# Ordering of the node-block loads into the three-place x_in ring on the sync queue

A Trainium2 kernel in raw Bass, reviewed for correctness before it was run.

## The reference

~~~python
import numpy as np
import jax
import jax.numpy as jnp
def _softmax(x, axis=-1):
    return jax.nn.softmax(x, axis=axis)
def _gelu(x):
    return jax.nn.gelu(x, approximate=True)
def _silu(x):
    return jax.nn.silu(x)
def _sigmoid(x):
    return jax.nn.sigmoid(x)
def _layernorm(x, axis=-1, eps=1e-05):
    m = jnp.mean(x, axis=axis, keepdims=True)
    v = jnp.var(x, axis=axis, keepdims=True)
    return (x - m) / jnp.sqrt(v + eps)
def _scatter_add(tgt, idx, src, axis=0):
    return tgt.at[idx].add(src)
def _segment_sum(src, seg, n):
    return jax.ops.segment_sum(src, seg, n)
kernel_name = 'mk_gnn_resnorm_d1_gnn_r64_3a7596'
def setup_inputs(seed: int=0):
    np.random.seed(seed)
    _w = jnp.asarray
    def _rec_inputs():
        import jax
        import jax.numpy as jnp
        _gk = jax.random.key(seed)
        x = -0.0005121 + 1.001 * jax.random.normal(jax.random.fold_in(_gk, 1), (100000, 32), jnp.float32)
        _s = jax.random.randint(jax.random.fold_in(_gk, 2), (12500,), 0, 100000, jnp.int32)
        _d = jax.random.randint(jax.random.fold_in(_gk, 3), (12500,), 0, 100000, jnp.int32)
        _loop = jnp.arange(100000, dtype=jnp.int32)
        src = jnp.concatenate([_s, _d, _loop])
        dst = jnp.concatenate([_d, _s, _loop])
        _o = jnp.argsort(dst, stable=True)
        src = src[_o]
        dst = dst[_o]
        edge_attr_4 = 0.000398945 + 1.00003 * jax.random.normal(jax.random.fold_in(_gk, 11), (1700000, 4), jnp.float32)
        return (x, src, dst, edge_attr_4)
    x, src, dst, edge_attr_4 = _rec_inputs()
    def _L0_gnn_setup():
        import jax, jax.numpy as jnp
        import numpy as np
        N_NODES = 100000
        N_EDGES = 25000
        IN_DIM = 32
        HID = 64
        OUT_DIM = 32
        EDGE_DIM = 4
        key = jax.random.key(seed)
        ks = jax.random.split(key, 12)
        x = jax.random.normal(ks[0], (N_NODES, IN_DIM), dtype=jnp.float32)
        edge_index = jax.random.randint(ks[1], (2, N_EDGES), 0, N_NODES, dtype=jnp.int32)
        edge_attr = jax.random.normal(ks[2], (N_EDGES, EDGE_DIM), dtype=jnp.float32)
        def lin(k, fan_in, fan_out):
            kw, kb = jax.random.split(k)
            bound = 1.0 / np.sqrt(fan_in)
            W = jax.random.uniform(kw, (fan_in, fan_out), minval=-bound, maxval=bound, dtype=jnp.float32)
            b = jax.random.uniform(kb, (fan_out,), minval=-bound, maxval=bound, dtype=jnp.float32)
            return (W, b)
        W1, b1 = lin(ks[3], 2 * IN_DIM, HID)
        W2, b2 = lin(ks[4], HID, 2 * HID)
        W3, b3 = lin(ks[5], 2 * HID, HID)
        W4, b4 = lin(ks[6], HID, OUT_DIM)
        return {'x': x, 'edge_index': edge_index, 'edge_attr': edge_attr, 'W1': W1, 'b1': b1, 'W2': W2, 'b2': b2, 'W3': W3, 'b3': b3, 'W4': W4, 'b4': b4}
    _L0_gnn_all = _L0_gnn_setup()
    _L0_gnn_in = {k: v for k, v in _L0_gnn_all.items() if k in ('W1', 'b1', 'W2', 'b2', 'W3', 'b3', 'W4', 'b4')}
    del _L0_gnn_all
    return {'x': x, 'src': src, 'dst': dst, 'edge_attr_4': edge_attr_4, 'L0_gnn_W1': _L0_gnn_in['W1'], 'L0_gnn_b1': _L0_gnn_in['b1'], 'L0_gnn_W2': _L0_gnn_in['W2'], 'L0_gnn_b2': _L0_gnn_in['b2'], 'L0_gnn_W3': _L0_gnn_in['W3'], 'L0_gnn_b3': _L0_gnn_in['b3'], 'L0_gnn_W4': _L0_gnn_in['W4'], 'L0_gnn_b4': _L0_gnn_in['b4']}
def reference(x, src, dst, edge_attr_4, L0_gnn_W1, L0_gnn_b1, L0_gnn_W2, L0_gnn_b2, L0_gnn_W3, L0_gnn_b3, L0_gnn_W4, L0_gnn_b4):
    import jax
    import jax.numpy as jnp
    def _L0_gnn_ref(x, edge_index, edge_attr, W1, b1, W2, b2, W3, b3, W4, b4):
        import jax, jax.numpy as jnp
        import numpy as np
        N_NODES = 100000
        N_EDGES = 25000
        IN_DIM = 32
        HID = 64
        OUT_DIM = 32
        EDGE_DIM = 4
        j_idx = edge_index[0]
        i_idx = edge_index[1]
        x_j = x[j_idx]
        x_i = x[i_idx]
        msg = jnp.concatenate([x_i, x_j - x_i], axis=-1)
        h = jax.nn.relu(msg @ W1 + b1)
        h = jax.nn.relu(h @ W2 + b2)
        h = jax.nn.relu(h @ W3 + b3)
        m = h @ W4 + b4
        s = jax.ops.segment_sum(m, i_idx, num_segments=N_NODES)
        cnt = jax.ops.segment_sum(jnp.ones((m.shape[0],), m.dtype), i_idx, num_segments=N_NODES)
        return s / jnp.maximum(cnt, 1.0)[:, None]
    edge_index = jnp.stack([src, dst])
    x = _layernorm(x + _L0_gnn_ref(x, edge_index, edge_attr_4, L0_gnn_W1, L0_gnn_b1, L0_gnn_W2, L0_gnn_b2, L0_gnn_W3, L0_gnn_b3, L0_gnn_W4, L0_gnn_b4), axis=-1)
    return x
_drawn_inputs = setup_inputs
def setup_inputs(seed=0):
    import zlib
    import numpy as np
    out = dict(_drawn_inputs(seed))
    spreads = {}
    factors = {'L0_gnn_W1': 3.404, 'L0_gnn_b1': 8.0, 'L0_gnn_W2': 2.729, 'L0_gnn_b2': 4.996}
    for name, (base, spread) in spreads.items():
        noise = np.random.default_rng([zlib.crc32(name.encode()), seed]).standard_normal(out[name].shape)
        drawn = base * np.exp(spread * noise) if base else spread * noise
        out[name] = jnp.asarray(drawn.astype(out[name].dtype))
    for name, factor in factors.items():
        out[name] = (out[name] * factor).astype(out[name].dtype)
    return out
~~~

## The kernel before

This version passed the check below.

Parts that the change does not touch are left out, as marked.

~~~python
import concourse.bass as bass
from concourse import mybir
from contextlib import ExitStack
F32 = mybir.dt.float32
I32 = mybir.dt.int32
ALU = mybir.AluOpType
ACT = mybir.ActivationFunctionType
AX = mybir.AxisListType
P = 128
EPS = 1e-5
NOWHERE = 1 << 20
SRC_BITS = 17
TOP = 8
def wait(eng, sem, value):
    if isinstance(value, int) and value <= 0:
        return
    eng.wait_ge(sem, value)
class Count:
    def __init__(self, eng, sem):
        self.eng, self.sem, self.n = eng, sem, 0
        self.built = 0
    def up(self, instruction):
# ... lines 23 to 25 left out
    def settle(self):
        wait(self.eng, self.sem, self.n)
def gnn_program(nc, x, src, dst, W1, b1, W2, b2, W3, b3, W4, b4, out):
    N, D = x.shape
    E = src.shape[0]
    H1, H2, H3 = W1.shape[1], W2.shape[1], W3.shape[1]
    ROW = D + 1
    assert (2 * D, H1, H2, H3, W4.shape[1]) == (64, 64, 128, 64, 32) and N < 1 << SRC_BITS
    EDGE_COLS = -(-E // P)
    LAST_COLS = E - (P - 1) * EDGE_COLS
    SLOTS = 240
    BATCHES = SLOTS // TOP
    CHAIN_STEPS = 4 * (10 + 12) + 6 * 2
    MERGE_STEPS = 2 + 5
    LAST_STEPS = 4 * 2
    LAST_RING = 4
    TABLE_PARTS = 6
    TURN_MARKS, TILE_MARKS = 4 * 3, 4
    KEY_TOP = 2048 + EDGE_COLS
    NPP = 16
    BLOCK = P * NPP
    FULL = N // BLOCK
    REST = (N - FULL * BLOCK) // NPP
    BLOCKS = FULL + 1
    assert 0 < REST < P and (N - FULL * BLOCK) % NPP == 0 and FULL % LAST_RING == 0
    HALF_TURN = "ABABXABX"
    HALF_LEN, HALF_BLOCKS, HALF_TILES = len(HALF_TURN), 3, 5
    PATTERN = HALF_TURN * 2
    LEN = len(PATTERN)
    TURNS = BATCHES // 4
    UNITS = PATTERN * TURNS + HALF_TURN + "AB" * (BLOCKS - HALF_BLOCKS * (2 * TURNS + 1))
    assert BATCHES == 4 * TURNS + 2 and UNITS.count("A") == BLOCKS and UNITS.count("X") == BATCHES
    RING = HALF_BLOCKS
    TILE_OF = [sum(k != "B" for k in UNITS[:u + 1]) - 1 for u in range(len(UNITS))]
    NUMBER_OF = [UNITS[:u + 1].count("X" if UNITS[u] == "X" else "A") - 1 for u in range(len(UNITS))]
    TILE_OF_BLOCK = [TILE_OF[u] for u in range(len(UNITS)) if UNITS[u] == "A"]
    FREE_AT = [max([v + 1 for v in range(len(UNITS)) if TILE_OF[v] == TILE_OF[u] - 2], default=0)
               for u in range(len(UNITS))]
    PER_TURN = {"unit": LEN, "tile": 2 * HALF_TILES, "A": 2 * HALF_BLOCKS, "X": 4}
# ... lines 65 to 73 left out
        return at(turn, pos, TILE_OF, PER_TURN["tile"])
    def number_of(turn, pos):
        return at(turn, pos, NUMBER_OF, PER_TURN["X" if kind(turn, pos) == "X" else "A"])
    def place_of(turn, pos, numbers, ring):
        return numbers[turn * LEN + pos if isinstance(turn, int) else LEN + pos] % ring
    def run_steps(eng, step, prologue):
        prologue()
        for pos in range(LEN):
            step(0, pos)
        with eng.Fori(1, TURNS) as turn:
            for pos in range(LEN):
                step(turn, pos)
        for pos in range(len(UNITS) - TURNS * LEN + 3):
            step(TURNS, pos)
    table = nc.dram_tensor("sums_of_messages", (N, ROW), F32).ap()
    x_centred = nc.dram_tensor("x_less_its_mean", (N, D), F32).ap()
    xc_blocks = x_centred[0:FULL * BLOCK, :].rearrange("(b p c) f -> b p (c f)", p=P, c=NPP)
    xc_rest = x_centred[FULL * BLOCK:N, :].rearrange("(p c) f -> p (c f)", c=NPP)
    x_blocks = x[0:FULL * BLOCK, :].rearrange("(b p c) f -> b p (c f)", p=P, c=NPP)
    x_rest = x[FULL * BLOCK:N, :].rearrange("(p c) f -> p (c f)", c=NPP)
    out_blocks = out[0:FULL * BLOCK, :].rearrange("(b p c) f -> b p (c f)", p=P, c=NPP)
    out_rest = out[FULL * BLOCK:N, :].rearrange("(p c) f -> p (c f)", c=NPP)
    table_blocks = table[0:FULL * BLOCK, :].rearrange("(b p c) f -> b p (c f)", p=P, c=NPP)
    table_rest = table[FULL * BLOCK:N, :].rearrange("(p c) f -> p (c f)", c=NPP)
    with ExitStack() as ctx:
        def sb(name, shape, dt=F32):
            return ctx.enter_context(nc.sbuf_tensor(name, shape, dt))
        def sem(name):
            return ctx.enter_context(nc.semaphore(name))
        src_sb = sb("src_sb", [P, EDGE_COLS], I32)
        dst_sb = sb("dst_sb", [P, EDGE_COLS], I32)
        nxt_sb = sb("nxt_sb", [P, EDGE_COLS], I32)
        key = sb("key", [P, EDGE_COLS], I32)
        key_f = key[:, :].bitcast(F32)
        work_a = sb("work_a", [P, EDGE_COLS])
        work_b = sb("work_b", [P, EDGE_COLS])
        extra = sb("extra", [P, EDGE_COLS])
        countdown = sb("countdown", [P, EDGE_COLS], I32)
        self_msg = sb("self_msg", [P, BLOCKS, NPP * D])
        ident = sb("ident", [P, P])
        ones = sb("ones", [P, P])
        before = sb("before", [P, P])
        earlier = sb("earlier", [P, P])
        w1_pair = sb("w1_pair", [P, P])
        w1_self = sb("w1_self", [P, P])
        w2_twice = sb("w2_twice", [P, P])
        w3_sb = sb("w3_sb", [P, H3])
        w4_pair = sb("w4_pair", [P, 2 * D])
        w4_sum = sb("w4_sum", [P, 2])
        w4_mean = sb("w4_mean", [P, 2])
        b1_sb = sb("b1_sb", [P, 1])
        b2_sb = sb("b2_sb", [P, 1])
        b3_sb = sb("b3_sb", [P, 1])
        base_row = sb("base_row", [P, ROW])
        base_tile = sb("base_tile", [P, NPP, ROW])
        stats = sb("stats", [P, 3])
        largest_fall = sb("largest_fall", [P, 1])
        extras_in_row = sb("extras_in_row", [P, 1])
        checks = sb("checks", [P, 3])
        flag_f = sb("flag_f", [P, 1])
        flag = sb("flag", [P, 1], I32)
        row_start = sb("row_start", [P, 1])
        node_base = sb("node_base", [P, 1])
        minus_slot = sb("minus_slot", [P, SLOTS])
        slot_base = sb("slot_base", [P, SLOTS])
        top = sb("top", [P, TOP])
        top_bits = top[:, :].bitcast(I32)
        mark = sb("mark", [P, 1])
        pool_mark = sb("pool_mark", [P, 1])
        key_count = sb("key_count", [P, TOP], I32)
        found = sb("found", [P, TOP])
        slot_dst = sb("slot_dst", [P, TOP])
        dst_of_slot = sb("dst_of_slot", [P, SLOTS + 2])
        src_index = sb("src_index", [P, 4, TOP], I32)
        dst_index = sb("dst_index", [P, 4, TOP], I32)
        out_index = sb("out_index", [P, 4, TOP], I32)
        gathered = sb("gathered", [P, 4, TOP, 2 * D])
        x_in = sb("x_in", [P, RING, NPP * D])
        x_mid = sb("x_mid", [P, RING, NPP * D])
        x_sum = sb("x_sum", [P, NPP])
        x_mean = sb("x_mean", [P, NPP])
        xT = sb("xT", [P, 2, 512])
        h1 = sb("h1", [P, 2, 512])
        h2 = sb("h2", [P, 2, 2, 512])
        h3 = sb("h3", [P, 2, 512])
        msg = sb("msg", [P, ROW, TOP + 1])
        same_run = sb("same_run", [P, ROW, TOP + 1])
        run_sum = sb("run_sum", [P, ROW, TOP + 1])
        first_part = sb("first_part", [P, ROW, TOP])
        first_add = sb("first_add", [P, ROW])
        first_sum = sb("first_sum", [P, ROW])
        is_first = sb("is_first", [P, TOP])
        run_end = sb("run_end", [P, TOP])
        not_first = sb("not_first", [P, TOP])
        rows_out = sb("rows_out", [P, 4, TOP, ROW])
        merge_dst = sb("merge_dst", [P, 1])
        merge_index = sb("merge_index", [P, 1], I32)
        merge_out = sb("merge_out", [P, 1], I32)
        merge_src = sb("merge_src", [P, 1], I32)
        dst_diag = sb("dst_diag", [P, P])
        equal = sb("equal", [P, P])
        equal_earlier = sb("equal_earlier", [P, P])
        repeats = sb("repeats", [P, 1])
        shifted = sb("shifted", [P, 1])
        first_of = sb("first_of", [P, 1])
        table_rows = sb("table_rows", [P, ROW])
        new_rows = sb("new_rows", [P, ROW])
        tile_msg = sb("tile_msg", [P, ROW])
        tile_x = sb("tile_x", [P, 4 * D])
        x_last = sb("x_last", [P, LAST_RING, NPP, D])
        sums = sb("sums", [P, LAST_RING, NPP, ROW])
        y = h2[:, :, :, :].rearrange("p a b n -> p (a b n)").rearrange("p (i c f) -> p i c f", i=LAST_RING, f=D)
        result = gathered[:, :, :, :].rearrange("p i s f -> p (i s f)").rearrange("p (i c f) -> p i c f", i=LAST_RING, f=D)
        square = xT[:, :, :].rearrange("p i (c f) -> p i c f", f=D)
        def small(tile, place):
            return tile[:, place * LAST_RING * NPP:(place + 1) * LAST_RING * NPP].rearrange("p (i c) -> p i c", c=NPP)
        counts, share, square_sum, std = small(work_a, 0), small(work_a, 1), small(work_a, 2), small(work_a, 3)
        rstd = work_a[:, 4 * LAST_RING * NPP:4 * LAST_RING * NPP + NPP]
        eps = sb("eps", [P, 1])
        def bank(name):
            return ctx.enter_context(nc.psum_tensor(name, [P, 512], F32))
        t_ps = [bank("t_ps0"), bank("t_ps1")]
        h1_ps, h2a_ps, h2b_ps, h3_ps = bank("h1_ps"), bank("h2a_ps"), bank("h2b_ps"), bank("h3_ps")
        self_ps, extra_ps = bank("self_ps"), bank("extra_ps")
        h2_ps = [h2a_ps, h2b_ps]
        pads_set = sem("pads_set")
        edges_in = sem("edges_in")
        zeros_set = sem("zeros_set")
        dve_set = sem("dve_set")
        weights_in = sem("weights_in")
        consts_set = sem("consts_set")
        pool_steps = sem("pool_steps")
        pool_marks = sem("pool_marks")
        dve_steps = sem("dve_steps")
        dve_last_steps = sem("dve_last_steps")
        stats_ready = sem("stats_ready")
        totals_ready = sem("totals_ready")
        flag_ready = sem("flag_ready")
        table_started = sem("table_started")
        base_ready = sem("base_ready")
        w4_ready = sem("w4_ready")
        x_loaded = [sem(f"x_loaded{i}") for i in range(RING)]
        slots_found = sem("slots_found")
        batch_gathered = [sem(f"batch_gathered{i}") for i in range(4)]
        difference_ready = sem("difference_ready")
        transposed = sem("transposed")
        xT_ready = sem("xT_ready")
        h1_done, h1_ready = sem("h1_done"), sem("h1_ready")
        h2_done, h2_ready = sem("h2_done"), sem("h2_ready")
        h3_done, h3_ready = sem("h3_done"), sem("h3_ready")
        msg_done = sem("msg_done")
        self_stored = sem("self_stored")
        extras_taken = sem("extras_taken")
        rows_ready = sem("rows_ready")
        rows_stored = [sem(f"rows_stored{i}") for i in range(4)]
        merge_asked = sem("merge_asked")
        diag_ready = sem("diag_ready")
        dst_spread = sem("dst_spread")
        equal_ready = sem("equal_ready")
        merged = sem("merged")
        merge_gathered = sem("merge_gathered")
        merge_rows_ready = sem("merge_rows_ready")
        merge_stored = sem("merge_stored")
        tile_gathered = sem("tile_gathered")
        tile_diff = sem("tile_diff")
        tile_pe = sem("tile_pe")
        tile_act = sem("tile_act")
        tile_msg_ready = sem("tile_msg_ready")
        table_done = sem("table_done")
        self_done = sem("self_done")
        last_loaded = [sem(f"last_loaded{i}") for i in range(LAST_RING)]
        share_ready = sem("share_ready")
        mean_added = sem("mean_added")
        mean_ready = sem("mean_ready")
        y_ready = sem("y_ready")
        square_ready = sem("square_ready")
        square_summed = sem("square_summed")
        std_ready = sem("std_ready")
        result_ready = sem("result_ready")
        result_stored = [sem(f"result_stored{i}") for i in range(LAST_RING)]
        centred_made = sem("centred_made")
        centred_stored = [sem(f"centred_stored{i}") for i in range(RING)]
        WEIGHT_LOADS = 18
        EDGE_LOADS = 9
        SPLIT = (P - 1) // 16 * 16
        def take_way(eng):
            eng.wait_ge(flag_ready, 1)
            return eng.value_load(flag[0:1, 0:1], min_val=0, max_val=1)
        block = ctx.enter_context(nc.Block())
        @block.sync
        def _(sp):
            sp.wait_ge(pads_set, 3)
            for tile, flat, n in ((dst_sb, dst, E), (nxt_sb, dst[1:E], E - 1), (src_sb, src, E)):
                for lo, hi in ((0, SPLIT), (SPLIT, P - 1)):
                    sp.dma_start(tile[lo:hi, :], flat[lo * EDGE_COLS:hi * EDGE_COLS].rearrange(
                        "(p c) -> p c", c=EDGE_COLS)).then_inc(edges_in, 16)
                cols = n - (P - 1) * EDGE_COLS
                sp.dma_start(tile[P - 1:P, 0:cols], flat[(P - 1) * EDGE_COLS:n].rearrange(
                    "(p c) -> p c", p=1)).then_inc(edges_in, 16)
            def load_block(b, ring, tiles, rest=False):
                wait(sp, centred_made, b - RING + 1)
                wait(sp, transposed, tiles)
                if rest:
                    sp.dma_start(x_in[0:REST, ring, :], x_rest).then_inc(x_loaded[ring], 16)
                else:
                    sp.dma_start(x_in[:, ring, :], x_blocks[b]).then_inc(x_loaded[ring], 16)
            def store_block(b, ring):
                wait(sp, centred_made, b + 1)
                sp.dma_start(xc_blocks[b], x_mid[:, ring, :]).then_inc(centred_stored[ring], 16)
            def start_table(part):
                n = FULL // TABLE_PARTS
                sp.dma_start(table_blocks[part * n:(part + 1) * n].rearrange("b p n -> p b n"),
                             base_tile[:, :, :].rearrange("p c f -> p (c f)").unsqueeze(1).to_broadcast([P, n, NPP * ROW])
                             ).then_inc(table_started, 16)
            def rest_of_blocks(tiles):
                load_block(FULL, FULL % RING, tiles, rest=True)
                for b in range(FULL - RING, FULL):
                    store_block(b, b % RING)
                wait(sp, centred_made, BLOCKS)
                sp.dma_start(xc_rest, x_mid[0:REST, FULL % RING, :]).then_inc(centred_stored[FULL % RING], 16)
            for b in range(RING):
                load_block(b, b, 0)
            way = take_way(sp)
            sp.wait_ge(base_ready, 1)
            sp.dma_start(table_rest, base_tile[0:REST, :, :].rearrange("p c f -> p (c f)")).then_inc(table_started, 16)
            with sp.If(way == 1):
                for b in range(RING, RING + TABLE_PARTS):
                    start_table(b - RING)
                    store_block(b - RING, b % RING)
                    load_block(b, b % RING, TILE_OF_BLOCK[b - RING] + 1)
                with sp.Fori(1 + TABLE_PARTS // RING, FULL // RING) as half:
                    for r in range(RING):
                        store_block((half - 1) * RING + r, r)
                        load_block(half * RING + r, r, (half - 1) * HALF_TILES + TILE_OF_BLOCK[r] + 1)
                rest_of_blocks(TILE_OF_BLOCK[FULL - RING] + 1)
            with sp.If(way == 0):
                for part in range(TABLE_PARTS):
                    start_table(part)
                with sp.Fori(1, FULL // RING) as half:
                    for r in range(RING):
                        store_block((half - 1) * RING + r, r)
                        load_block(half * RING + r, r, 0)
                rest_of_blocks(0)
            for ring in range(RING):
                sp.wait_ge(centred_stored[ring], 16 * len(range(ring, BLOCKS, RING)))
            sp.wait_ge(table_done, 1)
            def load_last(b, i, rest=False):
                wait(sp, y_ready, b - LAST_RING + 1)
                if rest:
                    sp.dma_start(sums[0:REST, i, :, :], table_rest).then_inc(last_loaded[i], 16)
                    sp.dma_start(x_last[0:REST, i, :, :], xc_rest).then_inc(last_loaded[i], 16)
                else:
                    sp.dma_start(sums[:, i, :, :], table_blocks[b]).then_inc(last_loaded[i], 16)
                    sp.dma_start(x_last[:, i, :, :], xc_blocks[b]).then_inc(last_loaded[i], 16)
            for i in range(LAST_RING):
                load_last(i, i)
            with sp.Fori(1, FULL // LAST_RING) as turn:
                for i in range(LAST_RING):
                    load_last(turn * LAST_RING + i, i)
            load_last(FULL, 0, rest=True)
        @block.scalar
        def _(act):
            act.wait_ge(zeros_set, 5)
            act.wait_ge(dve_set, 9)
            def column(v):
                return v.rearrange("(n a) -> n a", a=1)
            loads = []
            for h in (0, 1):
                loads += [(w1_pair[64 * h:64 * h + 64, 64 * h:64 * h + 64], W1),
                          (w2_twice[64 * h:64 * h + 64, :], W2),
                          (w4_pair[64 * h:64 * h + 64, D * h:D * h + D], W4),
                          (b1_sb[64 * h:64 * h + 64, :], column(b1)),
                          (b3_sb[64 * h:64 * h + 64, :], column(b3))]
            for q in range(4):
                loads.append((w1_self[D * q:D * q + D, 64 * (q % 2):64 * (q % 2) + 64], W1[0:D, :]))
            loads += [(w3_sb[:, :], W3), (b2_sb[:, :], column(b2)),
                      (base_row[:, 0:D], b4.rearrange("(a n) -> a n", a=1).to_broadcast([P, D]))]
            assert len(loads) == WEIGHT_LOADS - 1
            for place, what in loads:
                act.dma_start(place, what).then_inc(weights_in, 16)
            way = take_way(act)
            with act.If(way == 1):
                act.wait_ge(weights_in, 16 * (WEIGHT_LOADS - 1))
                def act_step(turn, pos):
                    u = turn * LEN + pos
                    if exists(turn, pos + 1) and kind(turn, pos + 1) != "B":
                        par = place_of(turn, pos + 1, TILE_OF, 2)
                        act.wait_ge(transposed, tile_of(turn, pos + 1) + 1)
                        wait(act, h1_done, at(turn, pos + 1, FREE_AT, LEN))
                        act.activation(xT[:, par, :], t_ps[par][:, :], ACT.Copy).then_inc(xT_ready, 1)
                    if exists(turn, pos):
                        act.wait_ge(h1_done, u + 1)
                        wait(act, h2_done, (u - 1) * 2)
                        act.activation(h1[:, pos % 2, :], h1_ps[:, :], ACT.Relu, bias=b1_sb[:, 0:1]).then_inc(h1_ready, 1)
                    if exists(turn, pos - 1):
                        for j in range(2):
                            act.wait_ge(h2_done, (u - 1) * 2 + j + 1)
                            wait(act, h3_done, (u - 2) * 2)
                            act.activation(h2[:, (pos - 1) % 2, j, :], h2_ps[j][:, :], ACT.Relu,
                                           bias=b2_sb[:, 0:1]).then_inc(h2_ready, 1)
                    if exists(turn, pos - 2):
                        act.wait_ge(h3_done, (u - 1) * 2)
                        wait(act, msg_done, u - 3)
                        act.activation(h3[:, (pos - 2) % 2, :], h3_ps[:, :], ACT.Relu, bias=b3_sb[:, 0:1]).then_inc(h3_ready, 1)
                    if exists(turn, pos - 3) and kind(turn, pos - 3) != "X":
                        half = "AB".index(kind(turn, pos - 3))
                        act.wait_ge(msg_done, u - 2)
                        place = self_msg[:, bass.ds(number_of(turn, pos - 3), 1), :].rearrange(
                            "p b (k h n) -> p (b k) h n", k=4, h=2)
                        act.activation(place[:, :, half, :], self_ps[:, 0:256].rearrange("p (k n) -> p k n", k=4),
                                       ACT.Copy).then_inc(self_stored, 1)
                def first_tile():
                    act.wait_ge(transposed, 1)
                    act.activation(xT[:, 0, :], t_ps[0][:, :], ACT.Copy).then_inc(xT_ready, 1)
                run_steps(act, act_step, first_tile)
                act.drain().then_inc(self_done, 1)
            with act.If(way == 0):
                act.wait_ge(weights_in, 16 * (WEIGHT_LOADS - 1))
                def act_tile(t):
                    act.wait_ge(tile_pe, t * 7 + 1)
                    act.activation(xT[:, 0, 0:P], t_ps[0][:, 0:P], ACT.Copy).then_inc(tile_act, 1)
                    act.wait_ge(tile_pe, t * 7 + 2)
                    act.activation(h1[:, 0, 0:P], h1_ps[:, 0:P], ACT.Relu, bias=b1_sb[:, 0:1]).then_inc(tile_act, 1)
                    for j in range(2):
                        act.wait_ge(tile_pe, t * 7 + 3 + j)
                        act.activation(h2[:, 0, j, 0:P], h2_ps[j][:, 0:P], ACT.Relu, bias=b2_sb[:, 0:1]).then_inc(tile_act, 1)
                    act.wait_ge(tile_pe, t * 7 + 6)
                    act.activation(h3[:, 0, 0:P], h3_ps[:, 0:P], ACT.Relu, bias=b3_sb[:, 0:1]).then_inc(tile_act, 1)
                act_tile(0)
                with act.Fori(1, EDGE_COLS) as t:
                    act_tile(t)
            def act_last(b, i):
                if not isinstance(b, int) or b < BLOCKS:
                    act.wait_ge(y_ready, b + 1)
                    wait(act, square_summed, b - 1)
                    act.activation(square[:, i % 2, :, :], y[:, i, :, :], ACT.Square).then_inc(square_ready, 1)
                if not isinstance(b, int) or 1 <= b <= BLOCKS:
                    j = (i - 1) % LAST_RING
                    act.wait_ge(square_summed, b)
                    wait(act, result_ready, b - LAST_RING)
                    act.activation(std[:, j, :], square_sum[:, j, :], ACT.Sqrt, bias=eps[:, 0:1],
                                   scale=1.0 / D).then_inc(std_ready, 1)
                if not isinstance(b, int) or 2 <= b:
                    j = (i - 2) % LAST_RING
                    act.wait_ge(result_ready, b - 1)
                    if isinstance(b, int) and b - 2 == FULL:
                        act.dma_start(out_rest, result[0:REST, j, :, :]).then_inc(result_stored[j], 16)
                    else:
                        act.dma_start(out_blocks[b - 2], result[:, j, :, :]).then_inc(result_stored[j], 16)
            for b in range(LAST_RING):
                act_last(b, b)
            with act.Fori(1, FULL // LAST_RING) as turn:
                for i in range(LAST_RING):
                    act_last(turn * LAST_RING + i, i)
            for b in range(FULL, BLOCKS + 2):
                act_last(b, b % LAST_RING)
            for i in range(LAST_RING):
                act.wait_ge(result_stored[i], 16 * len(range(i, BLOCKS, LAST_RING)))
        @block.tensor
        def _(pe):
            pe.wait_ge(consts_set, 4)
            pe.wait_ge(stats_ready, 1)
            pe.matmul(extra_ps[:, 0:3], ones[:, :], stats[:, :], start=True, stop=True)
            pe.matmul(extra_ps[:, 4:5], before[:, :], extras_in_row[:, :], start=True, stop=True).then_inc(totals_ready, 1)
            def merge(number):
                pe.wait_ge(diag_ready, number)
                pe.matmul(t_ps[1][:, 0:P], ones[:, :], dst_diag[:, :], start=True, stop=True).then_inc(dst_spread, 1)
                pe.wait_ge(equal_ready, number)
            way = take_way(pe)
            with pe.If(way == 1):
                pe.wait_ge(weights_in, 16 * (WEIGHT_LOADS - 1))
                pe.wait_ge(w4_ready, 2)
                def transposes(turn, pos):
                    par = place_of(turn, pos, TILE_OF, 2)
                    wait(pe, xT_ready, tile_of(turn, pos) - 1)
                    if kind(turn, pos) == "X":
                        buf = place_of(turn, pos, NUMBER_OF, 4)
                        pe.wait_ge(difference_ready, number_of(turn, pos) + 1)
                        tile = gathered[:, buf, :, :].rearrange("p s f -> p (s f)")
                    else:
                        ring = place_of(turn, pos, NUMBER_OF, RING)
                        rounds = at(turn, pos, [n // RING for n in NUMBER_OF], 2)
                        pe.wait_ge(x_loaded[ring], rounds * 16 + 16)
                        tile = x_in[:, ring, :]
                    for j in range(4):
                        last = pe.transpose(t_ps[par][:, j * P:(j + 1) * P], tile[:, j * P:(j + 1) * P], ident[:, :])
                    last.then_inc(transposed, 1)
                def pe_step(turn, pos):
                    u = turn * LEN + pos
                    if exists(turn, pos + 1) and kind(turn, pos + 1) != "B":
                        transposes(turn, pos + 1)
                    if exists(turn, pos):
                        k, par = kind(turn, pos), place_of(turn, pos, TILE_OF, 2)
                        pe.wait_ge(xT_ready, tile_of(turn, pos) + 1)
                        wait(pe, h1_ready, u)
                        lo, hi = {"A": (0, 64), "B": (64, P), "X": (0, P)}[k]
                        w = w1_pair if k == "X" else w1_self
                        pe.matmul(h1_ps[:, :], w[lo:hi, :], xT[lo:hi, par, :], start=True, stop=True).then_inc(h1_done, 1)
                    if exists(turn, pos - 1):
                        pe.wait_ge(h1_ready, u)
                        for j in range(2):
                            wait(pe, h2_ready, (u - 2) * 2 + j + 1)
                            pe.matmul(h2_ps[j][:, :], w2_twice[64 * j:64 * j + 64, :],
                                      h1[64 * j:64 * j + 64, (pos - 1) % 2, :], start=True, stop=True).then_inc(h2_done, 1)
                    if exists(turn, pos - 2):
                        wait(pe, h3_ready, u - 2)
                        for j in range(2):
                            pe.wait_ge(h2_ready, (u - 2) * 2 + j + 1)
                            pe.matmul(h3_ps[64 * j:64 * j + 64, :], w3_sb[:, :], h2[:, (pos - 2) % 2, j, :],
                                      start=True, stop=True).then_inc(h3_done, 1)
                    if exists(turn, pos - 3):
                        k, number = kind(turn, pos - 3), number_of(turn, pos - 3)
                        pe.wait_ge(h3_ready, u - 2)
                        if k == "X":
                            wait(pe, extras_taken, number)
                        else:
                            wait(pe, self_stored, number * 2 + "AB".index(k))
                        place = extra_ps if k == "X" else self_ps
                        for j in range(4):
# ... lines 493 to 523 left out
        def _(pool):
# ... lines 525 to 562 left out
            with pool.If(way == 1):
# ... lines 564 to 579 left out
                PAIRS = BATCHES // 2
# ... lines 581 to 642 left out
        def _(dve):
# ... lines 644 to 727 left out
            def centre(b, ring, rounds):
# ... lines 729 to 734 left out
                steps.settle()
                wait(dve, centred_made, b)
                wait(dve, centred_stored[ring], rounds * 16)
                dve.tensor_tensor(x_mid[:, ring, :].rearrange("p (c f) -> p c f", f=D), rows,
                                  x_mean[:, :].unsqueeze(2).to_broadcast([P, NPP, D]), ALU.subtract).then_inc(centred_made, 1)
            def search(pair, i, buf, lap):
                steps.settle()
# ... lines 742 to 745 left out
                steps.up(dve.match_replace(out=key_f, in_to_replace=top[:, :], in_values=key_f, imm_value=0.0))
                wait(dve, batch_gathered[buf], lap * (16 * 2 * TOP))
                steps.up(dve.tensor_scalar(src_index[:, buf, :], top_bits, (1 << SRC_BITS) - 1, None, ALU.bitwise_and))
                steps.up(dve.tensor_scalar(key_count[:, :], top_bits, SRC_BITS, None, ALU.logical_shift_right))
# ... lines 750 to 764 left out
            def runs(pair, i, buf, lap, last=False):
# ... lines 766 to 768 left out
                steps.settle()
                wait(dve, rows_ready, pair * 2 + i)
                steps.up(dve.tensor_copy(msg[:, :, 0:1], run_sum[:, :, TOP:TOP + 1]))
                dve.wait_ge(slots_found, BATCHES if last else pair * 2 + i + 2)
# ... lines 773 to 790 left out
                steps.up(dve.scalar_tensor_tensor(out=run_end[:, :], in0=here, scalar=float(NOWHERE), in1=run_end[:, :],
                                                  op0=ALU.subtract, op1=ALU.mult))
                wait(dve, rows_stored[buf], lap * (16 * TOP))
                steps.up(dve.tensor_tensor(rows_out[:, buf, :, :], run_sum[:, :, 1:TOP + 1].rearrange("p f s -> p s f"),
                                           base_row[:, :].unsqueeze(1).to_broadcast([P, TOP, ROW]), ALU.add))
# ... lines 796 to 800 left out
            with dve.If(way == 1):
                PAIRS = BATCHES // 2
# ... lines 803 to 839 left out
            with dve.If(way == 0):
# ... lines 841 to 852 left out
                def dve_tile(t):
                    steps.settle()
                    wait(dve, merge_stored, t * 16)
                    steps.up(dve.tensor_copy(merge_dst[:, :], dst_sb[:, bass.ds(t, 1)]))
                    steps.up(dve.tensor_copy(merge_src[:, :], src_sb[:, bass.ds(t, 1)]))
# ... lines 858 to 876 left out
            def dve_last(b, i, next_rounds, old_rounds):
# ... lines 878 to 880 left out
                if inside or b < BLOCKS:
                    dve.wait_ge(mean_ready, b + 1)
                    wait(dve, result_ready, b - LAST_RING + 1)
                    dve.tensor_tensor(y[:, i, :, :], x_last[:, i, :, :], sums[:, i, :, 0:D], ALU.add).then_inc(y_ready, 1)
                if inside or 1 <= b <= BLOCKS:
                    j = (i - 1) % LAST_RING
                    dve.wait_ge(square_ready, b)
                    wait(dve, std_ready, b - LAST_RING)
                    dve.tensor_reduce(square_sum[:, j, :], square[:, j % 2, :, :], AX.X, ALU.add).then_inc(square_summed, 1)
                if inside or 2 <= b:
                    j = (i - 2) % LAST_RING
                    dve.wait_ge(std_ready, b - 1)
                    wait(dve, result_ready, b - 2)
                    last_steps.up(dve.reciprocal(rstd, std[:, j, :]))
                    last_steps.settle()
                    wait(dve, result_stored[j], old_rounds * 16)
                    dve.tensor_tensor(result[:, j, :, :], y[:, j, :, :],
                                      rstd.unsqueeze(2).to_broadcast([P, NPP, D]), ALU.mult).then_inc(result_ready, 1)
# ... lines 899 to 910 left out
_INS = ["x", "src", "dst", "L0_gnn_W1", "L0_gnn_b1", "L0_gnn_W2", "L0_gnn_b2", "L0_gnn_W3", "L0_gnn_b3",
        "L0_gnn_W4", "L0_gnn_b4"]
def kernel(**inputs):
# ... lines 914 to 918 left out
    for name in _INS:
        a = np.ascontiguousarray(inputs[name])
        arrays[f"in_{name}"] = a
        args.append(nc.dram_tensor(f"in_{name}", a.shape, mybir.dt.from_np(a.dtype), kind="ExternalInput").ap())
    out = nc.dram_tensor("out_0", arrays["in_x"].shape, F32, kind="ExternalOutput").ap()
# ... lines 924 to 927 left out
~~~

## The change

The sync engine streams blocks of x into the ring `x_in`, while the Vector engine writes each block less its mean to `x_mid` and the sync engine stores that to DRAM. The change shortens `load_block` by dropping its own wait on `centred_made`. In the streaming loops `store_block` for the block that held the same place already waits for that count just before. The load keeps its wait on `transposed`, which covers the TensorEngine's use of the place.

~~~diff
--- before.py
+++ after.py
@@ -270,9 +270,8 @@
                 cols = n - (P - 1) * EDGE_COLS
                 sp.dma_start(tile[P - 1:P, 0:cols], flat[(P - 1) * EDGE_COLS:n].rearrange(
                     "(p c) -> p c", p=1)).then_inc(edges_in, 16)
             def load_block(b, ring, tiles, rest=False):
-                wait(sp, centred_made, b - RING + 1)
                 wait(sp, transposed, tiles)
                 if rest:
                     sp.dma_start(x_in[0:REST, ring, :], x_rest).then_inc(x_loaded[ring], 16)
                 else:
~~~

## The check

The check is the build for the chip, then a run in the instruction-level simulator with its race detector on. The run must end, and the outputs must be finite and agree with the reference within bounds. The ways it can end:

A. it passes
B. a data race: two accesses to the same memory (SBUF, PSUM or DRAM) that nothing orders, a PSUM bank conflict among them
C. a semaphore race: a wait that different increments can meet, or an increment or clear that is not ordered with a wait and can change what the wait sees
D. deadlock or hang: instructions wait on each other for ever, whether the build finds the cycle, the simulator stops, or the run times out
E. NaN or inf turns up in an output or on the way
F. wrong values: finite, but they differ from the reference by more than the check allows
G. a read of memory that was never written or still holds another tile's data, or an access out of bounds
H. the build refuses the kernel: no space, an operand or instruction that the hardware rules do not allow, or a check of the builder such as low-precision accumulation
I. the chip stops the program with an error

## The review, before the run

Sizes: N = 100000 and BLOCK = 2048, so FULL = 48, REST = 106, BLOCKS = 49 and RING = 3. Block b uses place b % 3 of `x_in`.

**Who touches `x_in`.** The sync queue's DMA writes it in `load_block`. The TensorEngine reads it in `transposes` (`tile = x_in[:, ring, :]`). The Vector engine reads it in `centre`, whose last instruction subtracts `x_mean` from `rows` and increments `centred_made`. The binding of `rows` is not shown, but the output `x_mid[:, ring, :]` and the deleted wait identify it as the `x_in` place. A load of block b therefore needs two releases: `transposed` for block b-3 and `centred_made >= b - 2`.

**First loads.** For b = 0, 1, 2 the deleted wait had a value of at most 0 and did nothing. Safe.

**Unrolled loads, way 1 (b = 3..8).** `store_block(b - RING, b % RING)` comes first and waits `centred_made >= b - 2`, the same value. Safe.

**Loops, both ways (half = 1 or 3 up to 15).** `store_block((half - 1) * RING + r, r)` waits for `(half-1)*3 + r + 1`. The deleted wait on block `half*3 + r` asked for the same number. Safe through block 47.

**`rest_of_blocks`.** Here the order is reversed. `load_block(FULL, FULL % RING, tiles, rest=True)` comes before `for b in range(FULL - RING, FULL): store_block(...)`. Block 48 goes into place 0, which held block 45, so it needs `centred_made >= 46`. The last wait the sync engine made on that semaphore is in `store_block(44, 2)`, for 45. The wait for 46 comes only after this DMA has been issued.

**Can `transposed` supply the order in way 1?** `TILE_OF_BLOCK[45]` is 75: seven turns of 10 tiles, plus 5 for the half turn. The load waits `transposed >= 76`. That proves load 45 landed (256 on `x_loaded[0]`) and that the TensorEngine has read it. It says nothing of `centre(45)`, a second and independent reader.

Unit 120 is A of block 45, and its transposes open `pe_step` 119. By then the TensorEngine has waited for `difference_ready >= 30`, and for `extras_taken >= 27` at unit 111's message. These concern searches and runs of extra batches. ScalarE's `xT_ready` depends on TensorEngine counts only.

Blocks 45 to 48 are the trailing `"AB"` units after all 30 batches. `gathered` has four places, so the searches likely run well ahead. The Vector schedule is in omitted lines. Only placing `centre(45)` before the last increment of `difference_ready` or before batch 26's runs would rescue the order, and that is improbable.

So the DMA into `x_in[0:106, 0, :]` and the Vector reads of block 45 are unordered. If the DMA wins, `x_sum` or the subtraction takes rows of block 48, and the nodes from 92160 come out wrong. If the read wins in simulated time, the values are right but the accesses still race.

**Way 0.** `rest_of_blocks(0)` has no `transposed` wait, so load 48 could even overlap load 45's own write. The given inputs have sorted destinations with self loops and look meant for way 1.

**Semaphores.** No increment was removed. `x_loaded[0]` reaches 17 × 16, and in way 1 load 45 is complete before load 48 starts, so no wait for 256 is met by the wrong DMA. `centred_stored` totals (17, 16 and 16 stores) are unchanged.

**Other hazards.** `x_mid` reuse is still guarded by `wait(dve, centred_stored[ring], rounds * 16)`. Its stores still wait for `centred_made`. Removing this wait cannot add a deadlock. Shapes, PSUM banks, dtypes and numerics are untouched, and the build sees only fewer waits.

The Trainium skill's page "DMA: Bandwidth & Descriptors" has the issuing engine wait on semaphores before dispatch, while the DMA engines never wait. Nothing later in the sync program can therefore hold this DMA back.

Least trust: the load of the partial block 48 at the head of `rest_of_blocks`.

A 6%, B 86%, C 3%, D 0.5%, E 0.5%, F 3%, G 0.5%, H 0.3%, I 0.2%

Forecast: B

## The result

The version failed with a data race.

~~~text
RaceCondition: Single-core race (core 0)
READ(x_in) without proper synchronization with prior op WRITE(x_in) that updates x_loaded0 to 272, but this READ only waited on x_loaded0 >= 256. The prior op is SDMA packets on HWDGE queue of SP (qSPDynamicHW) engines 0,1 (#109 on engine 0).
Prior Instruction I-177 :  SP DMACopy wait:S[transposed]>=76 out=[dt.float32@x_in_set:[[1536, 106], [1, 512]]] in=[dt.float32@in_x_set+3145728:[[512, 106], [1, 512]]] queue=qSPDynamicHW mode=Copy oob_is_err=True cce_op=AluOpType.bypass single_packet=False ant_dge_precooked=True  update:S[x_loaded0]+=16
Current Instruction I-5387 : DVE TensorReduce wait:S[dve_steps]>=759 out=[dt.float32@x_sum_set:[[16, 128], [1, 16]]] in=[dt.float32@x_in_set:[[1536, 128], [32, 16], [1, 32]]] op=AluOpType.add axis=AxisListType.X  update:S[dve_steps]++1
~~~

## The repair

A later version passed the same check. Against the failing version:

~~~diff
--- before.py
+++ after.py
@@ -279,20 +279,21 @@
             def store_block(b, ring):
                 wait(sp, centred_made, b + 1)
                 sp.dma_start(xc_blocks[b], x_mid[:, ring, :]).then_inc(centred_stored[ring], 16)
             def start_table(part):
                 n = FULL // TABLE_PARTS
                 sp.dma_start(table_blocks[part * n:(part + 1) * n].rearrange("b p n -> p b n"),
                              base_tile[:, :, :].rearrange("p c f -> p (c f)").unsqueeze(1).to_broadcast([P, n, NPP * ROW])
                              ).then_inc(table_started, 16)
             def rest_of_blocks(tiles):
+                store_block(FULL - RING, FULL % RING)
                 load_block(FULL, FULL % RING, tiles, rest=True)
-                for b in range(FULL - RING, FULL):
+                for b in range(FULL - RING + 1, FULL):
                     store_block(b, b % RING)
                 wait(sp, centred_made, BLOCKS)
                 sp.dma_start(xc_rest, x_mid[0:REST, FULL % RING, :]).then_inc(centred_stored[FULL % RING], 16)
             for b in range(RING):
                 load_block(b, b, 0)
             way = take_way(sp)
             sp.wait_ge(base_ready, 1)
             sp.dma_start(table_rest, base_tile[0:REST, :, :].rearrange("p c f -> p (c f)")).then_inc(table_started, 16)
             with sp.If(way == 1):
~~~

## Why

**Cause.** The deleted line was `wait(sp, centred_made, b - RING + 1)` in `load_block`. It kept a load out of a place of `x_in` until the Vector engine had finished with the block held there.

In the streaming loops the deletion costs nothing, because `store_block` for that same older block runs just before the load and waits for the same number. `rest_of_blocks` has the opposite order. It calls `load_block(FULL, FULL % RING, tiles, rest=True)` first, and only then the loop `for b in range(FULL - RING, FULL)` that holds the matching `store_block`.

**Numbers.** FULL is 48 and RING is 3, so the partial block 48 goes into place 0, last used by block 45.
- The load needs `centred_made >= 46`.
- The last wait on that semaphore before it, in `store_block(44, 2)`, is for 45.
- The wait for 46 comes in `store_block(45, 0)`, after the DMA has been issued.

What remains is `wait(sp, transposed, tiles)`, with `TILE_OF_BLOCK[45] + 1` = 76. It shows that the TensorEngine has transposed block 45. It says nothing about `centre` on the Vector engine, which reads the place separately.

**The message.** The prior instruction waits on `S[transposed]>=76` alone. Its source offset, 3145728, is 98304 × 32, the first row of block 48, and it writes 106 partitions at place 0. Blocks 0, 3, ..., 45 are sixteen loads of 16 on `x_loaded[0]`, which gives 256, and block 48 makes 272.

The current instruction is the Vector engine's reduction into `x_sum`, which has waited only for 256. It is therefore the reduction of block 45, and the tool places the write of block 48 before it. The wait for 256 is itself right: a wait for 272 would only make the engine read block 48 knowingly. What is missing is an order that holds the write back.

**Repair.** The new line `store_block(FULL - RING, FULL % RING)` ahead of the load removes the race. `FULL % RING` equals `(FULL - RING) % RING`, so this is the store of block 45 from its proper place. Its wait, `centred_made >= 46`, now stands before the load on the same sync queue. The last instruction of `centre` raises that semaphore, after `steps.settle()`, so 46 means that both the reduction and the subtraction have read block 45.

This restores the lost order and does not merely silence the tool. `rest_of_blocks` serves both ways, so the path with `way == 0` gains the same wait; the failing run did not take that path, since the recorded wait for 76 belongs to `way == 1`.

The new range, starting at `FULL - RING + 1`, only keeps block 45 from being stored twice. The stores on `centred_stored[0]` stay at 17. The early store waits for 46 at the point where the load of the first version did, and that version ended, so it adds no new way to block; in the lines shown, `centre` for block 45 waits for the fifteen earlier stores of place 0, which are already issued, as is load 45.

**Not settled.** The run stopped at the race, so no output values are shown. The Vector schedule that put `centre` of block 45 behind the load is in omitted lines. Putting the deleted wait back would also give the order; the version before had it and passed.

## On a chip

Yes, a chip could give wrong results: in the order the simulator took, block 45's mean or centred rows on partitions 0 to 105 can come from block 48, with no check in the printed code to report it. This rests on the code's missing wait and on the Trainium skill's page "DMA: Bandwidth & Descriptors", which says that any semaphore wait happens on the issuing sequencer before dispatch and that the DMA engines themselves do not wait on semaphores. Which side would win on silicon is not shown.

## The review in hindsight

The review was right, and the deciding step was to compare the order of calls at every caller of `load_block`. It passed the unrolled loads and the loops because `store_block` came first there, and stopped at `rest_of_blocks`, where "the order is reversed". Its `transposed >= 76` stands in the message, and its 46 needed and 45 held follow from the code.

The second useful step was to name two readers of the place, the TensorEngine and the Vector engine, and to show that `transposed` speaks for only one. It also kept the case apart from a semaphore race by noting that load 45 is complete before load 48 starts when `way == 1`.

One point was left as a likelihood: whether the omitted Vector schedule could order `centre` of block 45 before the load. The review called that improbable without lines to prove it, and the run confirmed that no such order exists.

## What to carry to other kernels

When a wait is removed because a neighbouring call already makes it, compare the order of the two calls at every call site, the prologue, the tail and each branch included. A ring place with two readers on different engines needs a release that covers each of them; a count from one says nothing of the other unless a chain of waits ties the two. When a race message says that a read waited for too small a count, check whether the wait is right and the next write came too early.
